# A change to a kernel

A Trainium2 kernel in Tile for eight cores. Each change is traced through the code before it is run; then its result is given, and at the end why.

## The inputs

From the reference program:

~~~python
kernel_name = 'mk_conv_seq_d1_conv_nchw256_8f67ee'
_drawn_inputs = setup_float32
def setup_float32(seed: int = 0):
    np.random.seed(seed)
    _w = jnp.asarray
    def _rec_inputs():
        import jax
        import jax.numpy as jnp
        _gk = jax.random.key(0)
        x = 7.22e-05 + 1 * jax.random.normal(jax.random.fold_in(_gk, 1), (32, 256, 32, 32), jnp.float32)
        return x
    x = _rec_inputs()
    def _L0_conv_setup():
        import jax, jax.numpy as jnp
        import numpy as np
        GROUPS = 8
        EPS = 1e-05
        def _group_norm(x, w, b):
            B, C, H, W = x.shape
            xr = x.reshape(B, GROUPS, C // GROUPS, H, W)
            mean = xr.mean(axis=(2, 3, 4), keepdims=True)
            var = xr.var(axis=(2, 3, 4), keepdims=True)
            h = (xr - mean) * jax.lax.rsqrt(var + EPS)
            h = h.reshape(B, C, H, W)
            return h * w[None, :, None, None] + b[None, :, None, None]
        key = jax.random.key(0)
        ks = jax.random.split(key, 4)
        B, C, H, W = (32, 256, 32, 32)
        x = jax.random.normal(ks[0], (B, C, H, W), dtype=jnp.float32)
        norm_w = jnp.ones((C,), dtype=jnp.float32)
        norm_b = jnp.zeros((C,), dtype=jnp.float32)
        qkv_w = jax.random.normal(ks[1], (3 * C, C), dtype=jnp.float32) * (1.0 / np.sqrt(C))
        qkv_b = jnp.zeros((3 * C,), dtype=jnp.float32)
        proj_w = jax.random.normal(ks[2], (C, C), dtype=jnp.float32) * (1.0 / np.sqrt(C))
        proj_b = jnp.zeros((C,), dtype=jnp.float32)
        return {'x': x, 'norm_w': norm_w, 'norm_b': norm_b, 'qkv_w': qkv_w, 'qkv_b': qkv_b, 'proj_w': proj_w, 'proj_b': proj_b}
    _L0_conv_all = _L0_conv_setup()
    _L0_conv_in = {k: v for k, v in _L0_conv_all.items() if k in ('norm_w', 'norm_b', 'qkv_w', 'qkv_b', 'proj_w', 'proj_b', )}
    del _L0_conv_all
    return {
        "x": x,
        "L0_conv_norm_w": _L0_conv_in["norm_w"],
        "L0_conv_norm_b": _L0_conv_in["norm_b"],
        "L0_conv_qkv_w": _L0_conv_in["qkv_w"],
        "L0_conv_qkv_b": _L0_conv_in["qkv_b"],
        "L0_conv_proj_w": _L0_conv_in["proj_w"],
        "L0_conv_proj_b": _L0_conv_in["proj_b"],
    }
def setup_float32(seed=0):
    import zlib
    import numpy as np
    out = dict(_drawn_inputs(seed))
    spreads = {'L0_conv_norm_w': (1.0, 0.2),
     'L0_conv_norm_b': (0.0, 0.1),
     'L0_conv_qkv_b': (0.0, 0.1),
     'L0_conv_proj_b': (0.0, 0.1)}
    factors = {}
    for name, (base, spread) in spreads.items():
        noise = np.random.default_rng([zlib.crc32(name.encode()), seed]).standard_normal(out[name].shape)
        drawn = base * np.exp(spread * noise) if base else spread * noise
        out[name] = jnp.asarray(drawn.astype(out[name].dtype))
    for name, factor in factors.items():
        out[name] = (out[name] * factor).astype(out[name].dtype)
    return out
def setup_inputs():
    return {k: jnp.asarray(v).astype(jnp.bfloat16) for k, v in setup_float32(0).items()}
~~~

## The kernel

This version passes the check below.

~~~python
import itertools
from concourse import mybir
from concourse import bass
from concourse.libnrt import PhysicalAddress, get_dma_mask_from_physical, logical_to_physical_core_id
from concourse.masks import make_identity
BF = mybir.dt.bfloat16
F32 = mybir.dt.float32
ALU = mybir.AluOpType
ACTF = mybir.ActivationFunctionType
ENG = mybir.EngineType
NB = 4
BLOCKS = [(b, q, 512) for b in range(NB - 1) for q in (0, 512)][:-1]
BLOCKS += [(NB - 2, q, 256) for q in (512, 768)]
BLOCKS += [(NB - 1, q, 256) for q in range(0, 1024, 256)]
NCH = len(BLOCKS)
WHOLE = 4
OWN_SEM = NCH - 2
CHUNKS = [c for n in range(NCH) for c in ([(n, (0, 1))] if n < WHOLE else [(n, (0,)), (n, (1,))])]
LN_SAFE = 40.0
def input_shard_spec():
    return {}
def target_of(arm):
    rank = arm.logical % 8
    pa = PhysicalAddress.from_phys(
        logical_to_physical_core_id(arm.logical - rank, arm.node_id_4), node_id=arm.node_id_4
    )
    return rank, pa
def kernel(tc, ins, outs):
    nc = tc.nc
    x = ins["x"].rearrange("b c h w -> b c (h w)")
    out = outs[0].rearrange("b c h w -> b c (h w)")
    with (
        tc.sbuf_pool(name="big", bufs=1) as big,
        tc.sbuf_pool(name="work", bufs=2) as work,
        tc.psum_pool(name="ps", bufs=2) as ps,
        tc.manual_schedule(engines={ENG.PE, ENG.Activation, ENG.DVE, ENG.Pool, ENG.SP}),
    ):
        land = [big.tile([128, 7, 2, nq] if n < WHOLE else [128, 2, 7, nq], BF, name=f"land{n}") for n, (_, _, nq) in enumerate(BLOCKS[:-1])]
        nq = BLOCKS[-1][2]
        tail0 = big.tile([128, 7, nq], BF, name="tail0")
        tail1 = big.tile([128, 7, nq + NCH], BF, name="tail1")
        final = big.tile([128, 2 * nq + NCH], BF, name="final")
        flags = tail1[:, :, nq:]
        mine = final[:, 2 * nq:]
        xt = [big.tile([128, 2, 1024], BF, name=f"xt{b}") for b in range(NB)]
        wqkv = big.tile([128, 6, 256], BF, name="wqkv")
        wp = big.tile([128, 2, 256], BF, name="wp")
        vrow = big.tile([14, 128], BF, name="vrow")
        nc.scalar.preload_act_table_set("natural_log_exp_and_others")
        for arm in tc.SwitchCoreId([ENG.SP, ENG.Activation], n=128):
            src = x[arm.logical % 8 * NB].rearrange("(h p) n -> p h n", p=128)
            nc.sync.dma_start(out=xt[0][:, 0:1], in_=src[:, 0:1])
            for i in range(2):
                nc.scalar.dma_start(out=xt[0][:, 1:2, i * 512:(i + 1) * 512], in_=src[:, 1:2, i * 512:(i + 1) * 512])
        def load_vec(eng, r0, name):
            src = ins[name].rearrange("(t p) -> t p", p=128)
            eng.dma_start(out=vrow[r0:r0 + src.shape[0], :], in_=src)
        w_src = ins["L0_conv_qkv_w"].rearrange("(t p) c -> p t c", p=128)
        load_vec(nc.sync, 0, "L0_conv_norm_w")
        nc.sync.dma_start(out=wqkv[:, 0:4], in_=w_src[:, 0:4])
        nc.sync.dma_start(out=wqkv[:, 4:6], in_=w_src[:, 4:6])
        nc.sync.dma_start(out=wp[:], in_=ins["L0_conv_proj_w"].rearrange("(t p) c -> p t c", p=128))
        warm = big.tile([128, 512], BF, name="warm")
        nc.vector.memset(warm[:], 0.0)
        ident = big.tile([128, 128], BF, name="ident")
        make_identity(nc, ident[:])
        load_vec(nc.gpsimd, 2, "L0_conv_norm_b")
        load_vec(nc.gpsimd, 4, "L0_conv_qkv_b")
        load_vec(nc.gpsimd, 10, "L0_conv_proj_b")
        G = big.tile([128, 128], F32, name="G")
        nc.vector.memset(G[:], 0.0)
        for g in range(4):
            nc.vector.memset(G[32 * g:32 * g + 32, 32 * g:32 * g + 32], 1.0 / 32)
        ones = big.tile([128, 128], BF, name="ones")
        nc.gpsimd.memset(ones[:], 1.0)
        spare = work.tile([128, 8, 512], BF, name="P", tag="P")
        junk = spare[:, 0:2, :].rearrange("p a n -> p (a n)")
        nc.gpsimd.memset(flags, 0.0)
        def mm_tile(dt=F32, n=512):
            return ps.tile([128, n], dt, name="mm", tag="mm", bufs=4)
        def sp_tile(dt=F32, n=2 * 512):
            return ps.tile([128, n], dt, name="sp", tag="sp", bufs=2)
        wps = sp_tile(F32, 512)
        def warm_up(k):
            for _ in range(2 * k):
                nc.tensor.matmul(wps[:, 0:256], lhsT=warm[:, 0:128], rhs=warm[:, 0:256], start=True, stop=True)
        warm_up(9)
        M32 = big.tile([128, 2, 256], F32, name="M32")
        Mbf = big.tile([128, 2, 256], BF, name="Mbf")
        W32 = big.tile([128, 2, 256], F32, name="W32")
        Wbf = big.tile([128, 2, 256], BF, name="Wbf")
        wpT = big.tile([128, 2, 256], BF, name="wpT")
        vec = big.tile([128, 12], F32, name="vec")
        vecb = big.tile([128, 12], BF, name="vecb")
        cst = big.tile([128, 4], F32, name="cst")
        vt = [big.tile([128, 8, 256], BF, name=f"vt{i}") for i in range(2)]
        state = [dict() for _ in range(NB)]
        late = []
        def flush():
            todo = sorted(late, key=lambda t: t[0])
            late.clear()
            for _, f in todo:
                f()
        def stats_dve(b, h):
            s = state[b]
            if "mv" not in s:
                s["mv"] = work.tile([128, 2, 2], F32, name="mv", tag="mv")
            st = work.tile([128, 2, 6], F32, name="st", tag="st")
            for i in range(2):
                nc.vector.bn_stats(st[:, i, :], xt[b][:, h, i * 512:(i + 1) * 512])
            nc.vector.bn_aggr(s["mv"][:, :, h], st[:].rearrange("p a s -> p (a s)"))
            mean, square = s["mv"][:, 0, h:h + 1], s["mv"][:, 1, h:h + 1]
            nc.vector.scalar_tensor_tensor(square, mean, mean, square, op0=ALU.mult, op1=ALU.add)
        def stats_act(b, h):
            s = state[b]
            if "mv" not in s:
                s["mv"] = work.tile([128, 2, 2], F32, name="mv", tag="mv")
            nc.scalar.activation(junk, xt[b][:, h, :], ACTF.Identity, scale=1.0 / 1024,
                                 accum_out=s["mv"][:, 0, h:h + 1])
            nc.scalar.activation(junk, xt[b][:, h, :], ACTF.Square, scale=1.0 / 32,
                                 accum_out=s["mv"][:, 1, h:h + 1])
        def group(b, first=None, meanwhile=None):
            s = state[b]
            gps = mm_tile(F32, 4)
            nc.tensor.matmul(gps[:], lhsT=G[:], rhs=s["mv"][:].rearrange("p s h -> p (s h)"), start=True, stop=True)
            v2 = work.tile([128, 2], F32, name="v2", tag="v2")
            r = work.tile([128, 2], F32, name="r", tag="r")
            a = work.tile([128, 2], F32, name="a", tag="a")
            gm = work.tile([128, 2], F32, name="gm", tag="gm")
            mb = work.tile([128, 2], BF, name="mb", tag="mb")
            if first:
                first()
            nc.vector.tensor_copy(gm[:], gps[:, 0:2])
            nc.vector.tensor_mul(v2[:], gm[:], gm[:])
            nc.vector.scalar_tensor_tensor(v2[:], gps[:, 2:4], 1e-5, v2[:], op0=ALU.add, op1=ALU.subtract)
            nc.scalar.activation(v2[:], v2[:], ACTF.Ln)
            nc.scalar.activation(r[:], v2[:], ACTF.Exp, scale=-0.5)
            nc.gpsimd.tensor_copy(mb[:], gm[:])
            if meanwhile:
                meanwhile()
            nc.gpsimd.tensor_tensor(a[:], r[:], vec[:, 0:2], op=ALU.mult)
            s.update(r=r, a=a, mb=mb)
        def scale_one(b, key, src, urgent=False):
            s = state[b]
            s[key] = dst = work.tile([128, 2, 256], BF, name=key, tag=key)
            for h in range(2):
                if urgent:
                    nc.vector.tensor_scalar(dst[:, h, :], src[:, h, :], s["r"][:, h:h + 1], vec[:, h:h + 1],
                                            op0=ALU.mult, op1=ALU.mult)
                else:
                    eng = nc.vector if key == "Mb" else nc.gpsimd
                    eng.tensor_scalar_mul(dst[:, h, :], src[:, h, :], s["a"][:, h:h + 1])
        def offset(b, key, w, k):
            s = state[b]
            ups = mm_tile(F32, 2)
            for h in range(2):
                for c in range(2):
                    nc.tensor.matmul(ups[:, h:h + 1], lhsT=s[w][:, c, h * 128:(h + 1) * 128],
                                     rhs=s["mb"][:, c:c + 1], start=(c == 0), stop=(c == 1))
            s[key] = u = work.tile([128, 2], F32, name=key, tag=key, bufs=3)
            nc.vector.tensor_sub(u[:], cst[:, 2 * k:2 * k + 2], ups[:])
            if k == 0:
                nc.vector.tensor_mul(u[:], u[:], s["a"][:])
        def proj_t(b, q, h):
            s = state[b]
            if "t" not in s:
                s["t"] = work.tile([128, 2, 1024], BF, name="t", tag="t")
            p = mm_tile()
            for c in range(2):
                nc.tensor.matmul(p[:], lhsT=s["Mb"][:, c, h * 128:(h + 1) * 128],
                                 rhs=xt[b][:, c, q * 512:(q + 1) * 512], start=(c == 0), stop=(c == 1))
            return p
        def evac_t(b, q, h, p):
            s = state[b]
            dst = s["t"][:, h, q * 512:(q + 1) * 512]
            if h:
                nc.vector.tensor_scalar(dst, p[:], s["a"][:, h:h + 1], s["ut"][:, h:h + 1],
                                        op0=ALU.mult, op1=ALU.add)
            else:
                nc.scalar.activation(dst, p[:], ACTF.Identity, scale=s["a"][:, h:h + 1], bias=s["ut"][:, h:h + 1])
        def proj_v(b, j):
            s = state[b]
            p = mm_tile()
            for jj in range(2):
                for c in range(2):
                    nc.tensor.matmul(p[:, jj * 256:(jj + 1) * 256],
                                     lhsT=xt[b][:, c, (2 * j + jj) * 128:(2 * j + jj + 1) * 128],
                                     rhs=s["Wb"][:, c, :], start=(c == 0), stop=(c == 1))
            dst = vt[b % 2][:, 2 * j:2 * j + 2, :]
            copy = nc.vector.tensor_copy if j % 2 else nc.scalar.copy
            late.append((0, lambda: copy(dst, p[:].rearrange("p (j n) -> p j n", j=2))))
        blk = [dict() for _ in range(NCH)]
        def scores(n):
            b, q0, nq = BLOCKS[n]
            s = state[b]
            P = work.tile([128, 8, nq], BF, name="P", tag="P")
            A = work.tile([128, 2, nq], BF, name="A", tag="A")
            D = work.tile([128, nq], BF, name="D", tag="D")
            blk[n].update(P=P, D=D)
            def add(k):
                if k == 1:
                    nc.vector.tensor_add(A[:], P[:, 0:2, :], P[:, 2:4, :])
                else:
                    nc.vector.tensor_add(A[:], A[:], P[:, 2 * k:2 * k + 2, :])
                if k == (1 if n == NCH - 1 else 3):
                    nc.vector.tensor_add(D[:], A[:, 0, :], A[:, 1, :])
            g = 1024 // nq
            for k in range(8 // g):
                sp = sp_tile()
                for jj in range(g):
                    j = g * k + jj
                    for c in range(2):
                        nc.tensor.matmul(sp[:, jj * nq:(jj + 1) * nq], lhsT=xt[b][:, c, j * 128:(j + 1) * 128],
                                         rhs=s["t"][:, c, q0:q0 + nq], start=(c == 0), stop=(c == 1))
                flush()
                nc.scalar.activation(P[:, g * k:g * k + g, :], sp[:].rearrange("p (j n) -> p j n", j=g),
                                     ACTF.Exp, scale=1.0 / 16)
                for m in range(g * k // 2, g * (k + 1) // 2):
                    if m and (n < NCH - 1 or m == 1):
                        late.append((1, lambda m=m: add(m)))
                yield
        def attend(n, cc):
            b, q0, nq = BLOCKS[n]
            P, D = blk[n]["P"], blk[n]["D"]
            last = n == NCH - 1
            if last:
                og = [final[:, 0:nq], final[:, nq:2 * nq]]
            else:
                og = work.tile([128, 2, nq], BF, name="og" if n < OWN_SEM else f"og{n}", tag="og" if n < OWN_SEM else f"og{n}",
                               bufs=3 if n < OWN_SEM else 1)
                blk[n]["og"] = og
                og = [og[:, 0, :], og[:, 1, :]]
            rz = work.tile([128, 512], F32, name="rz", tag="rz")
            def invert(zb):
                ln = work.tile([128, 512], F32, name="ln", tag="ln")
                nc.scalar.activation(ln[:, 0:nq], zb[:, 0:nq], ACTF.Ln)
                nc.scalar.activation(rz[:, 0:nq], ln[:, 0:nq], ACTF.Exp, scale=-1.0)
                late.append((3, lambda: nc.vector.tensor_reduce(
                    mine[:, n:n + 1], ln[:, 0:nq], axis=mybir.AxisListType.X, op=ALU.max, apply_absolute_value=True)))
            if last:
                xu = big.tile([128, 2, nq], F32, name="xu")
                for h in range(2):
                    nc.gpsimd.tensor_scalar(xu[:, h, :], xt[b][:, h, q0:q0 + nq], state[b]["uo"][:, h:h + 1], None, op0=ALU.add)
            def finish(h, p):
                o = work.tile([128, 512], F32, name="o", tag="o")
                if last:
                    cuts = [slice(q, q + nq // 2) for q in (0, nq // 2)]
                    for c in cuts:
                        nc.vector.tensor_mul(o[:, c], p[:, c], rz[:, c])
                    for c in cuts:
                        nc.vector.tensor_tensor(og[h][:, c], o[:, c], xu[:, h, c], op=ALU.add)
                    ship(n, (h,), cc)
                    return
                nc.vector.tensor_mul(o[:, 0:nq], p[:, 0:nq], rz[:, 0:nq])
                nc.vector.scalar_tensor_tensor(og[h], o[:, 0:nq], state[b]["uo"][:, h:h + 1],
                                               xt[b][:, h, q0:q0 + nq], op0=ALU.add, op1=ALU.add)
                hs = next(hs for m, hs in CHUNKS if m == n and h in hs)
                if h == hs[-1]:
                    ship(n, hs, cc)
            def row_sums():
                zb = mm_tile()
                parts = [D[:], *(P[:, j, :] for j in range(4, 8))] if last else [D[:]]
                for i, part in enumerate(parts):
                    nc.tensor.matmul(zb[:, 0:nq], lhsT=ones[:], rhs=part, start=(i == 0), stop=(i == len(parts) - 1))
                late.append((0, lambda: invert(zb)))
            av = []
            for h in range(2):
                p = mm_tile()
                av.append(p)
                for jq in range(2):
                    for j in range(4 * jq, 4 * jq + 4):
                        nc.tensor.matmul(p[:, 0:nq], lhsT=vt[b % 2][:, j, h * 128:(h + 1) * 128], rhs=P[:, j, :],
                                         start=(j == 0), stop=(j == 7))
                        if last and (h, j) == (0, 1):
                            row_sums()
                    if h == 0 and jq == 1:
                        if not last:
                            row_sums()
                        late.append((2, lambda p=p: finish(0, p)))
                    elif h == jq == 1:
                        late.append((2, lambda p=p: finish(1, p)))
                    yield
        owed = []
        def ship(n, hs, cc):
            b, q0, nq = BLOCKS[n]
            k = CHUNKS.index((n, hs))
            h0, h1 = hs[0], hs[-1] + 1
            last = n == NCH - 1
            if last:
                src, dst = ((final[:, 0:nq], tail0[:]), (final[:, nq:], tail1[:]))[h0]
                own, lands = final[:, 0:2 * nq].rearrange("p (h n) -> p h n", h=2), [dst[:, :, 0:nq]]
            else:
                og = blk[n]["og"]
                src, dst = (og[:], land[n][:]) if n < WHOLE else (og[:, h0, :], land[n][:, h0])
                own = og[:]
                lands = [land[n][:, :, h] if n < WHOLE else land[n][:, h] for h in hs]
            if h1 == 2:
                nc.sync.dma_start(out=out[b, :, q0:q0 + nq].rearrange("(h p) n -> p h n", p=128), in_=own)
            out_r = out.rearrange("(r b) (h p) n -> b h p r n", b=NB, p=128)
            def store(eng, r0, r1):
                for h, t in zip(hs, lands):
                    eng.dma_start(out=out_r[b, h, :, r0:r1, q0:q0 + nq], in_=t[:, r0 - 1:r1 - 1])
            split, end = n >= NCH - 2, (n, hs) == CHUNKS[-1]
            parts = [(1, 4, cc.sems[k]), (4, 8, cc.sems[k + 4])] if split else [(1, 8, cc.sems[k])]
            def expect(arm, r0, r1, sem):
                tot = 0
                for r in range(r0, r1):
                    peer = logical_to_physical_core_id(arm.logical + r, arm.node_id_4)
                    tot += get_dma_mask_from_physical(peer, arm.pa.phys).bit_count()
                cc.wait_inc(sem, tot, acquire=[dst[:, r0 - 1:r1 - 1]])
            if split and (last or h0):
                owed.append((nc.scalar, expect, store, *parts[0]))
            if last or not split:
                owed.append((nc.sync, expect, store, *parts[-1]))
            if last and not end:
                engines = [ENG.Pool]
            else:
                engines = [ENG.Pool, ENG.SP, ENG.Activation] if end else [ENG.Pool, ENG.SP]
            for arm in tc.SwitchCoreId(engines, n=128):
                rank, pa = target_of(arm)
                if rank:
                    mask = get_dma_mask_from_physical(arm.pa.phys, pa.phys)
                    done = cc.sems[len(CHUNKS) + 4 + (mask.bit_count() == 16)] if n >= OWN_SEM else None
                    sem = next(sem for r0, r1, sem in parts if r0 <= rank < r1)
                    cc.remote_dma(dst[:, rank - 1], src, remote_sem=sem, pid=pa.pnc, routing_id=pa.rid,
                                  dma_engine_mask=mask, local_sem=done)
                    if done is not None:
                        cc.wait_inc(done, mask.bit_count(), acquire_for_writing=[src], block_collective=end)
                else:
                    if n == 0:
                        cc.wait_entry_barrier(synchronizes=[*(t[:] for t in land), tail0[:], tail1[:]])
                    if split and not last:
                        for part in parts[h0:]:
                            expect(arm, *part)
                            store(nc.sync, *part[:2])
                    elif end or not last:
                        for eng, wait, put, r0, r1, sem in owed:
                            wait(arm, r0, r1, sem)
                            put(eng, r0, r1)
            if end or not split:
                owed.clear()
        def run(*streams):
            todo = [[0, k, g] for k, g in streams]
            first = todo[0]
            while todo:
                st = min(todo, key=lambda t: (t[0] + (0.1 if t is first else 0.5)) / t[1])
                st[0] += 1
                if next(st[2], "end") == "end" or st[0] == st[1]:
                    for _ in st[2]:
                        pass
                    todo.remove(st)
        with tc.collective(replica_groups=[list(range(8))], shared_outs=[*(t[:] for t in land), tail0[:], tail1[:]], sems=len(CHUNKS) + 6) as cc:
            stats_act(0, 0)
            stats_dve(0, 1)
            for b in range(1, NB):
                nc.vector.memset(xt[b][:, 0:2, 0:1], 0.0)
            for arm in tc.SwitchCoreId([ENG.SP], n=128):
                for b in range(1, NB):
                    nc.sync.dma_start(out=xt[b][:], in_=x[arm.logical % 8 * NB + b].rearrange("(h p) n -> p h n", p=128))
            mps = [mm_tile(F32, 256), sp_tile(F32, 256)]
            def product(h, o):
                nc.tensor.matmul(mps[h][:], lhsT=wqkv[:, o, h * 128:(h + 1) * 128], rhs=wqkv[:, 2 + o, :],
                                 start=(o == 0), stop=(o == 1))
            product(1, 0)
            product(1, 1)
            vps = mm_tile(BF, 16)
            nc.tensor.transpose(vps[:, 0:12], vrow[0:12, :], ident[0:12, 0:12])
            nc.vector.tensor_copy(vec[:], vps[:, 0:12])
            nc.scalar.activation(W32[:, 1, :], mps[1][:], ACTF.Copy, scale=vec[:, 1:2])
            def other_half():
                product(0, 0)
                product(0, 1)
                nc.scalar.copy(M32[:, 0, :], mps[0][:])
            def cast():
                nc.gpsimd.tensor_copy(vecb[:], vec[:])
                nc.vector.tensor_copy(Mbf[:, 1, :], mps[1][:])
                nc.gpsimd.tensor_copy(Mbf[:, 0, :], M32[:, 0, :])
            group(0, other_half, cast)
            warm_up(1)
            tps = mm_tile(BF)
            for o in range(2):
                for t in range(2):
                    nc.tensor.transpose(tps[:, o * 256 + t * 128:o * 256 + (t + 1) * 128],
                                        wp[:, t, o * 128:(o + 1) * 128], ident[:])
            warm_up(2)
            cps = mm_tile(F32, 2)
            for h in range(2):
                hs = slice(h * 128, (h + 1) * 128)
                for o in range(2):
                    nc.tensor.matmul(cps[:, h:h + 1], lhsT=wqkv[:, 2 + o, hs], rhs=vecb[:, 4 + o:5 + o],
                                     start=(o == 0), stop=False)
                for c in range(2):
                    nc.tensor.matmul(cps[:, h:h + 1], lhsT=Mbf[:, c, hs], rhs=vecb[:, 2 + c:3 + c],
                                     start=False, stop=(c == 1))
            warm_up(1)
            s = state[0]
            s["Mb"] = work.tile([128, 2, 256], BF, name="Mb", tag="Mb")
            nc.vector.tensor_scalar(s["Mb"][:, 0, :], M32[:, 0, :], s["r"][:, 0:1], vec[:, 0:1], op0=ALU.mult, op1=ALU.mult)
            nc.scalar.activation(s["Mb"][:, 1, :], W32[:, 1, :], ACTF.Copy, scale=s["r"][:, 1:2])
            nc.vector.tensor_copy(cst[:, 0:2], cps[:])
            nc.vector.tensor_copy(wpT[:], tps[:].rearrange("p (h n) -> p h n", h=2))
            offset(0, "ut", "Mb", 0)
            p00 = proj_t(0, 0, 0)
            p01 = proj_t(0, 0, 1)
            evac_t(0, 0, 0, p00)
            nc.scalar.copy(M32[:, 1, :], mps[1][:])
            evac_t(0, 0, 1, p01)
            gw = mm_tile()
            for h in range(2):
                for o in range(2):
                    nc.tensor.matmul(gw[:, h * 256:(h + 1) * 256], lhsT=wqkv[:, 4 + o, h * 128:(h + 1) * 128],
                                     rhs=wpT[:, o, :], start=(o == 0), stop=(o == 1))
            p10 = proj_t(0, 1, 0)
            p11 = proj_t(0, 1, 1)
            nc.vector.tensor_copy(W32[:], gw[:].rearrange("p (h n) -> p h n", h=2))
            evac_t(0, 1, 0, p10)
            scale_one(0, "Wb", W32, True)
            evac_t(0, 1, 1, p11)
            nc.gpsimd.tensor_copy(Wbf[:], W32[:])
            def const_v():
                cps = mm_tile(F32, 2)
                for h in range(2):
                    hs = slice(h * 128, (h + 1) * 128)
                    for o in range(2):
                        nc.tensor.matmul(cps[:, h:h + 1], lhsT=wpT[:, o, hs], rhs=vecb[:, 8 + o:9 + o],
                                         start=(o == 0), stop=False)
                    for c in range(2):
                        nc.tensor.matmul(cps[:, h:h + 1], lhsT=Wbf[:, c, hs], rhs=vecb[:, 2 + c:3 + c],
                                         start=False, stop=(c == 1))
                nc.vector.tensor_add(cst[:, 2:4], cps[:], vec[:, 10:12])
                offset(0, "uo", "Wb", 1)
                yield
            def stats(b):
                for h in range(2):
                    stats_dve(b, h)
                    yield
            def pause():
                yield
            def scales(b):
                group(b)
                yield
                scale_one(b, "Mb", M32)
                scale_one(b, "Wb", W32)
                yield
            def make_t(b):
                for q in range(2):
                    for h in range(2):
                        if q + h == 0:
                            p = proj_t(b, 0, 0)
                            offset(b, "ut", "Mb", 0)
                        else:
                            p = proj_t(b, q, h)
                        late.append((0, lambda q=q, h=h, p=p: evac_t(b, q, h, p)))
                        yield
            def make_v(b):
                for j in range(4):
                    proj_v(b, j)
                    if b and j == 1:
                        offset(b, "uo", "Wb", 1)
                    yield
            def s_len(n):
                return 8 * BLOCKS[n][2] // 1024
            for n in range(NCH):
                b, q0, nq = BLOCKS[n]
                if n == 2:
                    flush()
                streams = [(s_len(n), scores(n))]
                if n:
                    streams.append((4, attend(n - 1, cc)))
                if n == 0:
                    streams.append((5, itertools.chain(make_v(0), const_v())))
                    streams.append((3, itertools.chain(pause(), stats(1))))
                elif n == 1:
                    streams.append((7, itertools.chain(pause(), scales(1), make_t(1))))
                elif q0 == 0:
                    streams.append((4, make_v(b)))
                    if b + 1 < NB:
                        streams.append((4, itertools.chain(stats(b + 1), scales(b + 1))))
                elif q0 >= 512 and b + 1 < NB:
                    if q0 == 512:
                        ts = make_t(b + 1)
                    streams.append((nq // 128, itertools.islice(ts, nq // 128)))
                run(*streams)
            for _ in attend(NCH - 1, cc):
                flush()
            top = big.tile([128, 2], F32, name="top")
            safe = big.tile([128, 1], mybir.dt.int32, name="safe")
            nc.vector.tensor_reduce(top[:, 0:1], flags, axis=mybir.AxisListType.XY, op=ALU.max)
            nc.vector.tensor_reduce(top[:, 1:2], mine, axis=mybir.AxisListType.X, op=ALU.max)
            nc.vector.tensor_scalar(safe[:], top[:, 0:1], top[:, 1:2], LN_SAFE, op0=ALU.max, op1=ALU.is_le)
        def redo(b):
            xf = xt[0]
            nc.sync.dma_start(out=xf[:], in_=x[bass.ds(b, 1)].rearrange("o (h p) n -> p (o h) n", p=128))
            k = 0
            s = state[0] = dict()
            for h in range(2):
                stats_dve(k, h)
            group(k)
            scale_one(k, "Mb", M32)
            scale_one(k, "Wb", W32)
            offset(k, "ut", "Mb", 0)
            offset(k, "uo", "Wb", 1)
            for q in range(2):
                for h in range(2):
                    evac_t(k, q, h, proj_t(k, q, h))
            for j in range(4):
                proj_v(k, j)
                flush()
            with tc.For_i(0, 1024, 128) as q0:
                qs = bass.ds(q0, 128)
                sp = sp_tile()
                for g in range(2):
                    for c in range(2):
                        nc.tensor.matmul(sp[:, g * 512:(g + 1) * 512], lhsT=s["t"][:, c, qs],
                                         rhs=xf[:, c, g * 512:(g + 1) * 512], start=(c == 0), stop=(c == 1))
                m = work.tile([128, 1], F32, name="m", tag="m")
                z = work.tile([128, 1], F32, name="z", tag="z")
                nc.vector.tensor_reduce(m[:], sp[:], axis=mybir.AxisListType.X, op=ALU.max)
                nc.vector.tensor_scalar_mul(m[:], m[:], -1.0 / 16)
                both = work.tile([128, 8, 512], BF, name="P", tag="P")
                P = both[:, 0:2, :].rearrange("p a n -> p (a n)")
                PT = both[:, 2:4, :].rearrange("p a n -> p (a n)")
                nc.scalar.activation(P, sp[:], ACTF.Exp, scale=1.0 / 16, bias=m[:], accum_out=z[:])
                nc.vector.reciprocal(z[:], z[:])
                nc.vector.tensor_scalar_mul(P, P, z[:])
                pp = sp_tile(BF, 1024)
                for j in range(8):
                    nc.tensor.transpose(pp[:, j * 128:(j + 1) * 128], P[:, j * 128:(j + 1) * 128], ident[:])
                nc.scalar.copy(PT, pp[:])
                og = work.tile([128, 2, 128], BF, name="og", tag="og", bufs=3)
                for h in range(2):
                    av = mm_tile()
                    for j in range(8):
                        nc.tensor.matmul(av[:, 0:128], lhsT=vt[k % 2][:, j, h * 128:(h + 1) * 128],
                                         rhs=PT[:, j * 128:(j + 1) * 128], start=(j == 0), stop=(j == 7))
                    nc.vector.scalar_tensor_tensor(og[:, h, :], av[:, 0:128], s["uo"][:, h:h + 1], xf[:, h, qs],
                                                   op0=ALU.add, op1=ALU.add)
                nc.sync.dma_start(out=out[bass.ds(b, 1), :, qs].rearrange("o (h p) n -> p (o h) n", p=128), in_=og[:])
        ok = nc.values_load(safe[0:1, 0:1], min_val=0, max_val=1)
        with tc.If(ok == 0, preferred_fallthrough_block=False):
            with tc.For_i(0, NB * 8, 1) as b:
                redo(b)
~~~

## The check

Each version is built for the chip and then run in the instruction-level simulator with its race detector on. The run must end, and the outputs must be finite and agree with the reference within bounds. A version can fail by a data race, a semaphore race, a deadlock, NaN or inf, wrong values, a read of memory that it has not written, or a refusal by the build. The simulator fills memory that was never written with NaN and refuses most reads of bytes that still belong to an earlier tile. Tile gives a tile its slot at its first write; tiles of one tag take their slots in the order in which the code first writes them, while other ready work may be reordered; a deadlock over slots is found when the kernel is built.

## Change 1, to the kernel above

~~~diff
--- before.py
+++ after.py
@@ -235,7 +235,7 @@
                 ln = work.tile([128, 512], F32, name="ln", tag="ln")
                 nc.scalar.activation(ln[:, 0:nq], zb[:, 0:nq], ACTF.Ln)
                 nc.scalar.activation(rz[:, 0:nq], ln[:, 0:nq], ACTF.Exp, scale=-1.0)
-                late.append((3, lambda: nc.vector.tensor_reduce(
+                late.append((1 if last else 3, lambda: nc.vector.tensor_reduce(
                     mine[:, n:n + 1], ln[:, 0:nq], axis=mybir.AxisListType.X, op=ALU.max, apply_absolute_value=True)))
             if last:
                 xu = big.tile([128, 2, nq], F32, name="xu")
@@ -245,8 +245,9 @@
                 o = work.tile([128, 512], F32, name="o", tag="o")
                 if last:
                     cuts = [slice(q, q + nq // 2) for q in (0, nq // 2)]
-                    for c in cuts:
-                        nc.vector.tensor_mul(o[:, c], p[:, c], rz[:, c])
+                    parts = p if h else [p[:, c] for c in cuts]
+                    for c, part in zip(cuts, parts):
+                        nc.vector.tensor_mul(o[:, c], part, rz[:, c])
                     for c in cuts:
                         nc.vector.tensor_tensor(og[h][:, c], o[:, c], xu[:, h, c], op=ALU.add)
                     ship(n, (h,), cc)
@@ -263,10 +264,19 @@
                 for i, part in enumerate(parts):
                     nc.tensor.matmul(zb[:, 0:nq], lhsT=ones[:], rhs=part, start=(i == 0), stop=(i == len(parts) - 1))
                 late.append((0, lambda: invert(zb)))
-            av = []
             for h in range(2):
+                if last and h:
+                    half = nq // 2
+                    ends = [mm_tile(F32, half) for _ in range(2)]
+                    for i, p in enumerate(ends):
+                        for j in range(8):
+                            nc.tensor.matmul(p[:], lhsT=vt[b % 2][:, j, 128:256], rhs=P[:, j, i * half:(i + 1) * half],
+                                             start=(j == 0), stop=(j == 7))
+                        if i:
+                            late.append((2, lambda: finish(1, [p[:] for p in ends])))
+                        yield
+                    return
                 p = mm_tile()
-                av.append(p)
                 for jq in range(2):
                     for j in range(4 * jq, 4 * jq + 4):
                         nc.tensor.matmul(p[:, 0:nq], lhsT=vt[b % 2][:, j, h * 128:(h + 1) * 128], rhs=P[:, j, :],
@@ -465,7 +475,12 @@
                 if n == 2:
                     flush()
                 streams = [(s_len(n), scores(n))]
-                if n:
+                if n and nq < 512:
+                    before = attend(n - 1, cc)
+                    for _ in range(2):
+                        next(before)
+                    streams.append((2, before))
+                elif n:
                     streams.append((4, attend(n - 1, cc)))
                 if n == 0:
                     streams.append((5, itertools.chain(make_v(0), const_v())))
~~~

### Trace

1. Hunks in the diff's order.
   - `invert`: the entry in `late` holding the `tensor_reduce` into `mine[:, n:n+1]` gets priority 1 instead of 3 for the last block. Touches `final`.
   - `finish`: for the last block and h=1, `p` is a list of two operands, one per cut. Touches `o`, `rz`, tag `mm`.
   - `attend`: `av` goes. For the last block and h=1, two `mm_tile(F32, 128)` tiles replace one tile of which 256 columns were used, with two yields and then `return`.
   - main loop: for `n and nq < 512`, `attend(n - 1, cc)` is advanced two steps before `run`, and joins it with length 2. aside, it touches `P`, `D`, `vt`, two `mm` tiles, and the entries pending in `late`.

2. Hunk 1. BLOCKS has 11 entries: n=0..4 with nq=512 (n=4 is (2,0,512)), n=5,6 with nq=256 at (2,512) and (2,768), n=7..10 with nq=256 in batch 3. `flush` copies and clears `late` before it runs the entries, so the reduce that `invert` appends runs one flush later. For n=10, `row_sums` comes in step 1, `invert` in flush 1, and the reduce in flush 2, now ahead of `finish(0)` at priority 2. Is column 10 of `mine` written before it is shipped? `final[:, nq:]` goes out with `finish(1)`, in flush 4. Yes, both before and after the change.

3. Hunk 2. For h=1, `parts = p` is a list of two [128,128] PSUM operands. `zip(cuts, parts)` pairs them with slices 0:128 and 128:256 of `o` and `rz`. Each multiply has one PSUM and one SBUF tensor input, and the PSUM page allows VectorE one tensor input from PSUM. For h=0 the list slices `p` exactly as before. The local name `parts` in `finish` is separate from those in `row_sums` and `ship`. The shapes agree.

4. Hunk 3. The closure is `lambda: finish(1, [p[:] for p in ends])`. The comprehension has its own `p`, and `ends` is not rebound. The earlier `lambda p=p: finish(0, p)` bound its tile by default argument. Each accumulation runs j=0..7 with start at 0 and stop at 7, in its own tile, and PSUM tiles are padded to a bank, so no group's clear touches another group. The last attend needs four `mm` tiles: p0, zb and two ends, with bufs=4. Is an older one still held? `finish(1)` of block 9 is emitted at the latest by the flush after step 1, before the ends are written. No cycle appears here. `return` after two yields still gives four yields in all, so the final loop calls `flush()` four times, the last after `finish(1)` is appended.

5. Hunk 4, the first trip: n=5, b=2, q0=512, nq=256. The new branch runs `before = attend(4, cc)` and calls `next` twice. Block 4 has nq=512 and is not last. Step one emits the j=0..3 matmuls of p0. Step two emits j=4..7, then at `h == 0 and jq == 1` calls `row_sums()` immediately. With `parts = [D[:]]`, that emits a matmul with `rhs=D[:]`. Question: has D of block 4 been written by then?

6. D's only writer is in `add`: `if k == (1 if n == NCH - 1 else 3): nc.vector.tensor_add(D[:], A[:, 0, :], A[:, 1, :])`. For n=4, g=2, so k runs 0..3 with m=k. `add(3)` is appended with `late.append((1, ...))` after the exp of the last step, k=3. Only a later `flush()` emits it. The calls of flush in this region are inside `scores`, before each exp, plus the one at `n == 2`.

7. Does `run` for n=4 flush again after that append? Scores steps have keys 0.025, 0.275, 0.525, 0.775. After the fourth yield `st[0] == st[1]`, so the generator is drained, which runs past the loop with no flush. The remaining streams at key 0.875 (`attend(3)`, `make_v(2)`, the stats/scales chain) contain no flush. So `add(3)` of block 4 is still in `late` when `run` returns.

8. Before the change, n=5 had scores as its first stream with key 0.1/2=0.05, against 0.125 for attend. Its `flush()` emitted `add(3)` before attend reached `row_sums`. The new code makes both attend steps precede every flush of trip 5, and no line between the end of `run` and `next(before)` flushes. The read of D is therefore traced before any write of that tile. Dependencies are taken from access history, so no writer exists for this matmul to wait on. Tile gives a slot at the first write, so D(4) has no written bytes behind it: either unassigned or with bytes of an earlier D.

9. Is `vt` affected too? In trip 4, `make_v(2)` steps at 0.125, 0.375, 0.625 and 0.875. The fourth appends the copy of `vt[0][:, 6:8, :]` after scores' last flush at 0.775, so it too is pending. The new step two reads `vt[0][:, 6]` and `[:, 7]`, which still hold batch 0's values. That memory is written, so by itself it would give finite wrong values for block 4. It is a second fault from the same move. P is safe: the exps are emitted directly by scores, not through `late`.

10. Middle trip n=7 and last trip n=10. Blocks 6 and 9 have g=4, so the last scores step k=1 appends m=2 and m=3, again after its flush. `add(3)` writes D and is pending when `attend(6)` or `attend(9)` takes its second early step. The D fault repeats on every trip from 5 to 10. Block 10 itself goes through the final loop, with `D` written at m=1 and a `flush()` after step one, while its `row_sums` is called in step one at `(h, j) == (0, 1)`. For n=10, `add(1)` was appended at k=0 and flushed at k=1, so that one is fine.

11. Could slots deadlock first? `mm` tiles of trip 4 end with p1(3), v2, gps, v3. Of these only p1(3) and v3 still have evacuations in `late`, and p0(4) and zb(4) fit in the two others. The pending entries come with the first flush of trip 5 and need no later PE work. The later `add(3)` would only wait for the early matmul's read of D. No cycle shows in the printed lines. How the builder words a read of a tile with no writer is not shown.

12. Weighing: hunks 1 to 3 hold. Hunk 4 puts the row-sum matmul of block n-1 ahead of the only write of its D, on every schedule, since it is the traced order. The stale `vt` half gives wrong values as well, but the unwritten D is refused or read as NaN earlier than an output comparison. The forecast is a read of memory that was never written or still belongs to an earlier tile. A builder refusal or deadlock over the unslotted tile is the lesser possibility.

Verdict before the run: it reads memory that it has not written, or goes out of bounds (chance of passing: 3 in 100).

### Result

The version read memory that it had not written, or went out of bounds.

~~~text
concourse.bass_interp.WorkerFailure: Worker process crashed during simulation: 2 (exit code 1), 3 (exit code 1), 4 (exit code 1), 5 (exit code 1), 6 (exit code 1), 7 (exit code 1), 8 (exit code 1)
Worker 2 raised RuntimeError: Attempt to read data for sbuf tensor D_1794 (id: 106) accessed memory that's potentially conflicting with
- D_1425 (line 198, id: 78)
(The other workers' errors are in this exception's `raised`, and on stderr.)
~~~

## Trying a fix

Steps 6 to 9 found it. `D_1425` (line 198), the earlier owner named by the message, is an older block's `D`; `D_1794` is the one read by `row_sums` while `add(3)` is still in `late`. A `flush()` before the two `next` calls also writes `vt` blocks 6 and 7 in time.

~~~diff
--- before.py
+++ after.py
@@ -477,4 +477,5 @@
                 streams = [(s_len(n), scores(n))]
                 if n and nq < 512:
+                    flush()
                     before = attend(n - 1, cc)
                     for _ in range(2):
~~~

The flush puts `add(3)` and the last `vt` copy ahead of both early steps on trips 5 to 10. It also evacuates the pending `mm` tiles. The fullest of trips 5 to 10 is trip 7, where two values tiles, `p1` and `ups` take exactly the four slots, after the flush in the first `scores` step has released p0 and zb. Sends keep their block order. The remaining risk is a fault in the last block's halves, which the crash hid; the trace's count of four tiles there holds. Chance of passing: 90 in 100.

The patched version passed the check.

The run confirms that the patched version builds, ends and agrees with the reference; it was not run on a chip. The patch cures the fault and keeps the head start, but `row_sums` now waits on PE for `add(3)`, ahead of the next block's score matmuls. No hunk was tested alone. The forecast's "on trips 5 to 10" holds for `add(3)`; the `vt` copy is pending only before trips 5 and 8. No other place needs mending.

## Why change 1 failed

The deciding rule is that dependencies follow the traced accesses and a tile gets its slot at its first write, so a read traced before that write has nothing to wait for. In the kernel before the change, the first `scores` step, with its `flush()`, ran ahead of attend's second step (0.375).

A chip would be harmed too: by the code, the matmul would sum stale bytes and give wrong softmax denominators (not run).

The trace in hindsight. The right cause was reached before the run. Steps 6 to 8 decided it, and their recounted keys agree with the code.

The result settles two doubts. Step 8 left D "either unassigned or with bytes of an earlier D", and the read met an earlier D's bytes. Step 12 kept a builder refusal or deadlock as the lesser possibility; the program was built and simulated. The passing run also bears out step 11's finding of no cycle, with one flush added.

Step 9's second fault, the late `vt` copy, is real in the code but not named by the message. The patched version lacks it, because the added `flush()` also emits that copy before the early steps.

To carry over. When a change advances a generator ahead of the loop that flushes a deferred-work list, list what is still pending at that point, and check that each tile the advanced steps read has already had its write emitted.
